# A change to a kernel

A Trainium2 kernel in raw Bass. Each change is traced through the code before it is run; then its result is given, and at the end why.

## The inputs

From the reference program:

~~~python
kernel_name = 'mk_decoder_preln_d2_seqx_r8_4beb38'
~~~

The reference program's inputs, by name, type and shape:

~~~text
x: float32 [4, 256, 256]
ctx_512: float32 [4, 1601, 64]
L0_attn_Wk: float32 [256, 256]
L0_attn_Wv: float32 [256, 256]
L0_attn_Wr: float32 [256, 256]
L0_attn_Wo: float32 [256, 256]
L0_attn_time_decay: float32 [16, 16]
L0_attn_time_first: float32 [16, 16]
L0_xattn_Wq: float32 [2048, 256]
L0_xattn_w_kc_q: float32 [16, 128, 192]
L0_xattn_w_kc_kv: float32 [16, 128, 64]
L0_xattn_W_qr: float32 [16, 192, 64]
L0_xattn_W_kr: float32 [16, 64, 64]
L0_xattn_Wo: float32 [256, 2048]
L0_ffn_gate_weight: float32 [8, 256]
L0_ffn_w1: float32 [8, 256, 256]
L0_ffn_w2: float32 [8, 256, 256]
L1_attn_w_qkv: float32 [3072, 256]
L1_attn_w_o: float32 [256, 2048]
L1_attn_qn_g: float32 [128]
L1_attn_qn_b: float32 [128]
L1_attn_kn_g: float32 [128]
L1_attn_kn_b: float32 [128]
L1_xattn_Wq: float32 [256, 256]
L1_xattn_Wkv_expand: float32 [512, 64]
L1_xattn_Wout: float32 [256, 256]
L1_ffn_router_w: float32 [16, 256]
L1_ffn_router_bias: float32 [16]
L1_ffn_Wu: float32 [16, 256, 128]
L1_ffn_Wg: float32 [16, 256, 128]
L1_ffn_Wd: float32 [16, 128, 256]
L1_ffn_Su: float32 [1, 256, 256]
L1_ffn_Sg: float32 [1, 256, 256]
L1_ffn_Sd: float32 [1, 256, 256]
~~~

## The kernel

This version passes the check below. Parts that the changes do not touch are left out, as marked.

~~~python
from contextlib import ExitStack
import numpy as np
import concourse.bass as bass
from concourse import mybir
P = 128
F32 = mybir.dt.float32
F32R = mybir.dt.float32r
BF16 = mybir.dt.bfloat16
ALU = mybir.AluOpType
ACT = mybir.ActivationFunctionType
AX = mybir.AxisListType.X
LN_EPS = 1e-5
B, T, C = 4, 256, 256
NT = B * T // P
KC = C // P
HALF = 512
L = 1601
LT = (L + P - 1) // P
LREST = L - (LT - 1) * P
D = 64
H = 16
PAIRS = H // 2
# ... lines 23 to 28 left out
class PsumBanks:
# ... lines 30 to 32 left out
        self.taken = {e: 0 for e in emptied}
# ... lines 34 to 47 left out
    def emptied(self, key):
        _, by, n = self.jobs[key]
# ... lines 50 to 54 left out
def decoder(nc, x, ctx_512, L0_attn_Wk, L0_attn_Wv, L0_attn_Wr, L0_attn_Wo, L0_attn_time_decay, L0_attn_time_first,
# ... lines 56 to 60 left out
    with ExitStack() as ctx:
        base = [nc.sbuf_base]
        def sb(name, shape, dt=F32):
            return ctx.enter_context(nc.sbuf_tensor(name, shape, dt))
        def sem(name):
            return ctx.enter_context(nc.semaphore(name))
        X = sb("X", [P, NT, C])
        ident = sb("ident", [P, P])
# ... lines 69 to 71 left out
        ones = sb("ones", [P, P])
        pool_tick = sb("pool_tick", [P, 8])
        arena = nc.sbuf_base
        room = nc.sbuf_usable_end - arena
        def at(name, offset, shape, dt=F32):
            size = int(np.prod(shape[1:])) * 4
            assert offset + size <= room, (name, offset + size, room)
            return nc.alloc_sbuf_tensor_at(name, shape, dt, offset=arena + offset)
# ... lines 80 to 83 left out
        PS = ctx.enter_context(nc.psum_tensor("PS", [P, 8 * 512], F32))
# ... lines 85 to 96 left out
        KVR = at("KVR", 91168, [P, B, LT, D])
# ... lines 98 to 100 left out
        DUP = at("DUP", 192768, [P, LT, 2 * D])
# ... lines 102 to 111 left out
        WkrT = at("WkrT", 24576, [D, H * D])
        x_woT = at("x_woT", 28672, [P, H, C])
        W1 = at("W1", 65536, [P, KC, H * QW])
        W2 = at("W2", 112672, [P, PAIRS, 2, 256])
        cosq = at("cosq", 129056, [P, 3, HALF])
        sinq = at("sinq", 135200, [P, 3, HALF])
        zc = at("zc", 141344, [P, 2, 3, HALF])
        zs = at("zs", 153632, [P, 2, 3, HALF])
        qlo = [at("qlo0", 165920, [P, HALF], F32R), at("qlo1", 199424, [P, HALF], F32R)]
# ... lines 121 to 135 stand in the diff
        f_w2 = at("f_w2", 16384, [P, E0, KC, C])
        f_rev = at("f_rev", 36352, [P, NT, E1])
        f_tri = at("f_tri", 37376, [P, P])
        f_l = at("f_l", 38400, [P, NT, E1])
# ... lines 140 to 223 left out
        q_moved = [sem("query_low_parts_moved_even"), sem("query_low_parts_moved_odd")]
# ... lines 225 to 245 left out
        phase_ended = sem("phase_ended")
# ... lines 247 to 260 left out
        wqr_shift = sem("wqr_shifted")
        q_high = sem("query_high_parts")
        dup_ready = sem("kv_duplicated")
# ... lines 264 to 280 stand in the diff
        comb_ready = sem("combine_ready")
        sq_ready = sem("squares_ready")
        m_part = sem("rotated_parts")
# ... lines 284 to 286 left out
        si_ready = sem("sums_inverted")
        sn_ready = sem("softmax_ready")
        mask_set = sem("causal_mask_ready")
# ... lines 290 to 307 stand in the diff
        def expert(w, e):
            return w[:, e, :] if len(w.shape) == 3 else w[:, e, :, :].rearrange("p k i -> p (k i)")
        A_UNITS = [(b, g, st) for b in range(B) for g in range(HKV) for st in range(2)]
# ... lines 311 to 313 left out
        def ended(eng, n):
            eng.drain().then_inc(phase_ended, 1)
            eng.wait_ge(phase_ended, 4 * (n + 1))
        @block.tensor
        def _(pe):
# ... lines 319 to 323 left out
            def mm(o, a, b, start=True, stop=True, **kw):
                return nc.tensor.matmul(o, a, b, start=start, stop=stop, **kw)
# ... lines 326 to 419 left out
            def q_job(n):
# ... lines 421 to 423 left out
                for c, r in enumerate((zc, zs)):
                    mm(ps[0:64, :], W2[:, p, c, 0:64], r[:, s, 0, :], c == 0, False, skip_group_check=True)
                    mm(ps[64:128, :], W2[:, p, c, 192:256], r[:, s, 2, :], c == 0, False, skip_group_check=True)
                for c, r in enumerate((zc, zs)):
                    last = mm(ps, W2[:, p, c, 64:192], r[:, s, 1, :], False, c == 1, skip_group_check=True)
                last.then_inc(filled, 1)
            wait_ht(1)
            z_jobs(0)
            for n in range(2 * PAIRS):
                if n + 1 < 2 * PAIRS:
# ... lines 434 to 512 stand in the diff
            turn_x(2)
            ended(pe, 4)
            pe.wait_ge(moe0_loaded, 16 * 5)
# ... lines 516 to 524 left out
            def rank0():
# ... lines 526 to 528 left out
                mm(ps[:, 0:NT * E0], ones[:, :], f_pre[:, :, 0:E0], False, True).then_inc(filled, 1)
            def up0(n, it):
                e, cols = n // 2, slice(n % 2 * HALF, (n % 2 + 1) * HALF)
# ... lines 532 to 696 left out
            def up1(key, by, i, n):
                e, cols = n // 2, slice(n % 2 * HALF, (n % 2 + 1) * HALF)
# ... lines 699 to 725 left out
        def _(act):
            steps = [0]
            def link(ins):
                steps[0] += 1
                ins.then_inc(act_step, 1)
                act.wait_ge(act_step, steps[0])
# ... lines 732 to 751 left out
            nc.scalar.activation(r_dec[:, :], r_dec[:, :], ACT.Exp, scale=-1.0).then_inc(decay_exp, 1)
            link(nc.scalar.activation(r_tf[:, :], r_tf[:, :], ACT.Exp))
            ht_out(0)
            for ct in range(KC):
                for half in range(2):
                    cols = slice(half * HALF, (half + 1) * HALF)
                    act.wait_ge(*banks.emptied(("kvr", 0, ct, half)))
                    nc.scalar.activation(r_w[:, ct, cols], r_w[:, ct, cols], ACT.Exp).then_inc(w_exp, 1)
            for ct in range(KC):
                for half in range(2):
                    cols = slice(half * HALF, (half + 1) * HALF)
                    ps = banks.take(("kvr", 2, ct, half), "act")
                    act.wait_ge(*banks.filled(("kvr", 2, ct, half)))
                    nc.scalar.activation(r_sig[:, ct, cols], ps, ACT.Sigmoid).then_inc(emptied["act"], 1)
# ... lines 766 to 770 left out
            for g in range(2):
                for kc in range(KC):
                    act.wait_ge(*banks.filled(("ht", 1, g, kc)))
                    nc.scalar.activation(z_HTh[:, g, kc, :], banks.bank(("ht", 1, g, kc)), ACT.Copy).then_inc(x_high1, 1)
# ... lines 775 to 778 left out
            nc.scalar.activation(*wqr_half(1), ACT.Copy).then_inc(wqr_shift, 1)
            for g in range(2):
                copy_out(("wkr", g), WkrT[:, g * HALF:(g + 1) * HALF], lambda ps: ps[0:D, :])
# ... lines 782 to 784 left out
            for n in range(2 * PAIRS):
                p, half = n // 2, n % 2
                act.wait_ge(*banks.filled(("q", p, half)))
                for s in range(2):
                    rows = slice(s * D, (s + 1) * D)
# ... lines 790 to 837 stand in the diff
            copy_out(("gT", 0), g_T[:, 0, :], lambda ps: ps[:, 0:E0])
            copy_out(("gT", 1), g_T[:, 1, :], lambda ps: ps[:, 0:E0])
            for half in range(2):
                for kc in range(KC):
                    cols = slice(half * HALF, (half + 1) * HALF)
                    nc.scalar.activation(f_HTh[:, kc, cols], HT[2][:, kc, cols], ACT.Copy).then_inc(x_high0, 1)
            def weights_high(e):
                if e >= 3:
                    act.wait_ge(*banks.filled(("d0", 2 * e - 5, 1)))
                for i, w in enumerate((f_w1, f_w2)):
                    nc.scalar.activation(f_wh[:, e % 3, i, :], expert(w, e), ACT.Copy).then_inc(w_high0, 1)
            def gelus(n):
# ... lines 850 to 857 left out
                nc.scalar.activation(f_hh[:, n % 3, :, :], f_h[:, n % 3, :, :], ACT.Copy).then_inc(h_high0, 1)
# ... lines 859 to 861 left out
            for n in range(2 * E0):
# ... lines 863 to 865 left out
                if n == 0:
                    act.wait_ge(e_shift, 1)
                    nc.scalar.activation(f_e[:, :, 0:E0], f_b[:, :, 0:E0], ACT.Exp).then_inc(e_exp, 1)
# ... lines 869 to 881 left out
            def scaled(n):
                act.wait_ge(hinv_ready, n + 1)
                act.wait_ge(m_sum, n + 1)
                for h in range(4):
                    m1 = a_m1[:, n % 6, h * P:(h + 1) * P]
                    ins = nc.scalar.activation(m1, m1, ACT.Copy, scale=a_ss[:, n % 4, h:h + 1])
# ... lines 888 to 905 left out
            def softmax_units(tag, units, base_n, scale):
                for k in range(len(units) + 3):
                    if k < len(units):
# ... lines 909 to 914 left out
                        for i in range(st + 1):
                            ps = banks.take((tag, "s", k, i), "act")
                            for j in range(per):
                                h = i * per + j
                                ins = nc.scalar.activation(s_sc[:, k % 4, h, 0:nk], ps[:, j * nk:(j + 1) * nk], ACT.Exp,
                                                           bias=s_nb[:, k % 3, h:h + 1], scale=scale,
                                                           accum_out=s_sm[:, k % 3, h:h + 1])
# ... lines 922 to 983 left out
        def _(dve):
            steps = [0]
            def link(ins):
                steps[0] += 1
                ins.then_inc(dve_step, 1)
                dve.wait_ge(dve_step, steps[0])
# ... lines 990 to 1016 left out
            def added(tag):
                def add(t):
# ... lines 1019 to 1038 left out
            for ct in range(KC):
                for half in range(2):
                    cols = slice(half * HALF, (half + 1) * HALF)
# ... lines 1042 to 1074 left out
            for p in range(PAIRS):
                ps = banks.take(("w2", p), "dve")
                dve.wait_ge(*banks.filled(("w2", p)))
                src = ps.rearrange("p (c w) -> p c w", c=2)
# ... lines 1079 to 1081 left out
                V.tensor_copy(W2[:, p, :, 192:256], src[:, :, 192:256]).then_inc(emptied["dve"], 1)
            ended(dve, 1)
            dve.wait_ge(rope_loaded, 32)
            def rotate(n):
                p, half, s = n // 2, n % 2, n % 2
                for j in range(3):
# ... lines 1088 to 1093 left out
                    V.tensor_tensor(zs[:, s, j, :], ps, sinq[:, j, :], ALU.mult).then_inc(emptied["dve"], 1)
            def lows(n):
# ... lines 1096 to 1098 left out
                if n >= 2:
                    dve.wait_ge(q_moved[s], 32 * (n // 2))
                for i in range(2):
                    rows = slice(i * D, (i + 1) * D)
                    hi = QALL[rows, p, 2 * half:2 * half + 2, i, :].bitcast(F32)
                    ins = V.tensor_tensor(qlo[s][rows, :].rearrange("p (b t) -> p b t", b=2),
                                          ps[rows, :].rearrange("p (b t) -> p b t", b=2), hi, ALU.subtract)
                ins.then_inc(emptied["dve"], 1)
            rotate(0)
            for n in range(2 * PAIRS):
                if n + 1 < 2 * PAIRS:
# ... lines 1110 to 1165 stand in the diff
            def bcast(a, n):
                return a.unsqueeze(2).to_broadcast([P, a.shape[1], n])
            def first_choice(src, E, dst, m):
                link(V.tensor_reduce(f_mx[:, m, :], src, AX, ALU.max))
                link(V.tensor_tensor(f_v[:, :, 0:E], src, bcast(f_mx[:, m, :], E), ALU.is_equal))
                link(V.tensor_tensor(f_v[:, :, 0:E], f_v[:, :, 0:E], f_rev[:, :, 0:E], ALU.mult))
                link(V.tensor_reduce(f_mx[:, 3, :], f_v[:, :, 0:E], AX, ALU.max))
                link(V.tensor_tensor(dst, f_v[:, :, 0:E], bcast(f_mx[:, 3, :], E), ALU.is_equal))
            for half in range(2):
                for kc in range(KC):
                    cols = slice(half * HALF, (half + 1) * HALF)
                    dve.wait_ge(x_high0, KC * half + kc + 1)
                    V.tensor_tensor(f_HTl[:, kc, cols], HT[2][:, kc, cols], f_HTh[:, kc, cols].bitcast(F32),
                                    ALU.subtract).then_inc(x_low0, 1)
            def weights_low(e):
                for i, (w, wl) in enumerate(((f_w1, f_w1l), (f_w2, f_w2l))):
                    dve.wait_ge(w_high0, 2 * e + i + 1)
                    V.tensor_tensor(expert(wl, e), expert(w, e), f_wh[:, e % 3, i, :].bitcast(F32),
                                    ALU.subtract).then_inc(w_low0, 1)
# ... lines 1185 to 1191 left out
            V.tensor_tensor(f_b[:, :, 0:E0], lg, bcast(f_mx[:, 0, :], E0), ALU.subtract).then_inc(e_shift, 1)
            link(V.memset(f_pre[:, 0, :], 0.0))
            for t in range(1, NT):
                dve.wait_ge(mask_ready, t - 1) if t > 1 else None
                V.tensor_tensor(f_pre[:, t, 0:E0], f_pre[:, t - 1, 0:E0], f_oh[:, t - 1, 0:E0], ALU.add).then_inc(mask_ready, 1)
# ... lines 1197 to 1205 left out
            def weigh(key, n, e):
# ... lines 1207 to 1210 left out
                for tt in range(2):
                    t = 4 * (n % 2) + 2 * key[2] + tt
                    ins = V.scalar_tensor_tensor(X[:, t, :], ps[:, tt * C:(tt + 1) * C], f_comb[:, t, e:e + 1], X[:, t, :],
# ... lines 1214 to 1246 left out
            def parts(n):
# ... lines 1248 to 1252 left out
                src, m1, m2 = ps.rearrange("p (h d) -> p h d", h=4), m1_of(n), a_m2[:, n % 2, :].rearrange("p (h d) -> p h d", h=4)
# ... lines 1254 to 1275 left out
            def softmax_units(tag, units, base_n, scale, after):
                for k in range(len(units) + 4):
                    if k < len(units):
                        st = units[k][-1]
                        per = 4 // (st + 1)
                        for i in range(st + 1):
                            key = (tag, "s", k, i)
                            dve.wait_ge(*banks.filled(key))
                            ins = V.tensor_reduce(s_mx[:, k % 3, i * per:(i + 1) * per],
# ... lines 1285 to 1310 left out
            for half in range(2):
                for kc in range(KC):
                    cols = slice(half * HALF, (half + 1) * HALF)
# ... lines 1314 to 1349 left out
        def _(pool):
            G = nc.gpsimd
            steps = [0]
            def link(ins):
                steps[0] += 1
                ins.then_inc(pool_step, 1)
                pool.wait_ge(pool_step, steps[0])
            link(G.memset(r_ones[:, :], 1.0))
            G.memset(ones[:, :], 1.0).then_inc(ones_set, 1)
            G.memset(KVR[:, :, LT - 1, :], 0.0).then_inc(kv_cleared, 1)
# ... lines 1360 to 1366 left out
            pool.drain().then_inc(kv_roped, 1)
            ended(pool, 0)
            G.memset(W2[:, :, :, :], 0.0).then_inc(w2_cleared, 1)
            def split(p):
                w = W1[:, :, 3 * P * p:3 * P * (p + 1)]
                link(G.tensor_copy(z_w[p][0][:, :, :], w))
                G.tensor_tensor(z_w[p][1][:, :, :], w, z_w[p][0][:, :, :].bitcast(F32), ALU.subtract).then_inc(w1_split, 1)
# ... lines 1374 to 1376 left out
            def doubled(b):
                for s in range(2):
                    G.tensor_copy(DUP[:, :, s * D:(s + 1) * D], KVR[:, b, :, :]).then_inc(dup_ready, 1)
            doubled(0)
            for p in range(2, PAIRS):
                if p == PAIRS - 1:
                    pool.wait_ge(*banks.filled(("z", 0, 1, 2)))
                split(p)
# ... lines 1385 to 1419 stand in the diff
                pool.wait_ge(gqa_bcast, 16 * 6)
                gain, bias = a_gb[:, 2 * i, :], a_gb[:, 2 * i + 1, :]
                link(G.tensor_tensor(a_gc[:, i, s, :], a_cos[:, s, :], gain, ALU.mult))
                link(G.tensor_tensor(a_gs[:, i, s, 0:64], a_sin[:, s, 0:64], gain[:, 64:128], ALU.mult))
                link(G.tensor_tensor(a_gs[:, i, s, 64:128], a_sin[:, s, 64:128], gain[:, 0:64], ALU.mult))
                link(G.tensor_tensor(a_bt[:, i, s, :], a_cos[:, s, :], bias, ALU.mult))
                link(G.tensor_tensor(a_tmp[:, s, 0:64], a_sin[:, s, 0:64], bias[:, 64:128], ALU.mult))
                link(G.tensor_tensor(a_tmp[:, s, 64:128], a_sin[:, s, 64:128], bias[:, 0:64], ALU.mult))
                link(G.tensor_tensor(a_bt[:, i, s, :], a_bt[:, i, s, :], a_tmp[:, s, :], ALU.add))
                pool.drain().then_inc(tables_ready, 1)
            for n in range(2 * E0):
# ... lines 1431 to 1433 left out
                G.tensor_tensor(f_hl[:, n % 3, :, :], f_h[:, n % 3, :, :], f_hh[:, n % 3, :, :].bitcast(F32),
                                ALU.subtract).then_inc(h_low0, 1)
            ended(pool, 5)
            def rotated(n):
                pool.wait_ge(m_part, n + 1)
                G.tensor_tensor(a_m1[:, n % 6, :], a_m1[:, n % 6, :], a_m2[:, n % 2, :], ALU.add).then_inc(m_sum, 1)
            def biased(n):
# ... lines 1441 to 1443 left out
                G.tensor_tensor(m1, m1, a_bt[:, i, s, :].unsqueeze(1).to_broadcast([P, 4, P]), ALU.add).then_inc(qk_ready, 1)
# ... lines 1445 to 1450 left out
            G.memset(y_v[:, :, :, :, :], 0.0).then_inc(v_cleared, 1)
            def over_sums(n, unit, base_n):
                nk = P * (unit[-1] + 1)
                pool.wait_ge(si_ready, base_n + n + 1)
                for h in range(4):
                    ins = G.tensor_scalar(s_sc[:, n % 4, h, 0:nk], s_sc[:, n % 4, h, 0:nk], s_ri[:, n % 4, h:h + 1], 1.0,
# ... lines 1457 to 1461 left out
            def masked_keys(k, heads=range(8)):
                ct, b = k // B, k % B
                for h in heads:
                    ins = G.tensor_scalar(y_km[:, b, ct, h, :], y_kr[:, ct, b * T:(b + 1) * T], y_hm[:, h:h + 1], 1.0,
# ... lines 1466 to 1485 left out
            for n in range(2 * E1X):
# ... lines 1487 to 1489 left out
                G.tensor_tensor(m_hl[:, n % 3, :], m_h[:, n % 3, :], m_hh[:, n % 3, :].bitcast(F32), ALU.subtract).then_inc(h_low, 1)
            ended(pool, 9)
        @block.sync
        def _(sp):
            xv = x.rearrange("b (t p) c -> (b t) p c", p=P)
            ov = out.rearrange("b (t p) c -> (b t) p c", p=P)
            sp.dma_start(ident[:, :], ident_c).then_inc(consts_loaded, 16)
# ... lines 1497 to 1505 left out
            for b in range(B):
                whole = (LT - 1) * P
                sp.dma_start(KVR[:, b, 0:LT - 1, :], ctx_512[b, 0:whole, :].rearrange("(t p) d -> p t d", p=P)).then_inc(kv_loaded, 16)
                sp.dma_start(KVR[0:LREST, b, LT - 1, :], ctx_512[b, whole:L, :]).then_inc(kv_loaded, 16)
# ... lines 1510 to 1519 left out
            for n in range(2 * PAIRS):
                p, half, s = n // 2, n % 2, n % 2
                sp.wait_ge(*banks.emptied(("q", p, half)))
                for i in range(2):
# ... lines 1524 to 1529 stand in the diff
            sp.dma_start(f_tri[:, :], tri_c).then_inc(moe0_loaded, 16)
            sp.dma_start(f_w1[:, :, :, :], L0_ffn_w1.rearrange("e (k p) i -> p e k i", p=P)).then_inc(moe0_loaded, 16)
            sp.dma_start(f_w2[:, :, :, :], L0_ffn_w2.rearrange("e (k p) i -> p e k i", p=P)).then_inc(moe0_loaded, 16)
            sp.dma_start(a_nat[:, :, :], L1_attn_w_qkv.rearrange("(o p) c -> p o c", p=P)).then_inc(gqa_loaded, 16)
            sp.dma_start(a_wo[:, :, :], L1_attn_w_o.rearrange("(o p) k -> p o k", p=P)).then_inc(gqa_loaded, 16)
            sp.wait_ge(phase_ended, 4 * 5)
            sp.dma_start(a_cos[:, :, :], cos1_c).then_inc(gqa_bcast, 16)
            sp.dma_start(a_sin[:, :, :], sin1_c).then_inc(gqa_bcast, 16)
            for i, a in enumerate((L1_attn_qn_g, L1_attn_qn_b, L1_attn_kn_g, L1_attn_kn_b)):
                sp.dma_start(a_gb[:, i, :], a.partition_broadcast(P)).then_inc(gqa_bcast, 16)
            sp.wait_ge(phase_ended, 4 * 6)
# ... lines 1541 to 1545 left out
            for b in range(B):
                sp.dma_start(y_lat[:, 2 * b:2 * b + 2, :], ctx_512[b, 0:T, :].rearrange("(t p) d -> p t d", p=P)).then_inc(lat_loaded, 16)
# ... lines 1548 to 1561 left out
            sp.wait_ge(phase_ended, 4 * 10)
# ... lines 1563 to 1565 left out
def shape_constants():
# ... lines 1567 to 1573 left out
    half = QW // 2
# ... lines 1575 to 1580 left out
    rows = lambda t: t.reshape(LT, P, D).transpose(1, 0, 2)
# ... lines 1582 to 1586 left out
    rows = lambda t: np.concatenate([t, t], -1).reshape(2, P, P).transpose(1, 0, 2)
# ... lines 1588 to 1600 left out
def kernel(**inputs):
# ... lines 1602 to 1608 left out
    for name in _INS + _CONSTS:
        a = _np.ascontiguousarray(inputs[name] if name in inputs else consts[name])
        arrays[f"in_{name}_dram"] = a
        args.append(nc.dram_tensor(f"in_{name}_dram", a.shape, _mybir.dt.from_np(a.dtype), kind="ExternalInput").ap())
    for i, (shape, dtype) in enumerate(_OUTS):
        dt = _mybir.dt.from_np(_np.dtype(dtype))
        args.append(nc.dram_tensor(f"out_{i}_dram", shape, dt, kind="ExternalOutput").ap())
# ... lines 1616 to 1619 left out
~~~

## The check

Each version is built for the chip and then run in the instruction-level simulator with its race detector on. The run must end, and the outputs must be finite and agree with the reference within bounds. A version can fail by a data race, a semaphore race, a deadlock, NaN or inf, wrong values, a read of memory that it has not written, or a refusal by the build. The simulator fills memory that was never written with NaN and refuses most reads of bytes that still belong to an earlier tile.

## Change 1, to the kernel above

~~~diff
--- before.py
+++ after.py
@@ -121,15 +121,17 @@
         QALL = at("QALL", 0, [P, PAIRS, B, 2, T], F32R)
         z_w = [[at(f"z_w{p}{i}", 8192 * (p or PAIRS - 1) + 3072 * i, [P, KC, 3 * P], F32R) for i in range(2)] for p in range(PAIRS)]
         z_HTh, z_HTl = at("z_HTh", 176384, [P, 2, KC, HALF], F32R), at("z_HTl", 168192, [P, 2, KC, HALF], F32R)
-        KH = [at("KH0", 65536, [P, L + 1], F32R), at("KH1", 80576, [P, L + 1], F32R)]
-        KL = [at("KL0", 71968, [P, L + 1], F32R), at("KL1", 104480, [P, L + 1], F32R)]
-        SC = [[at(f"S{s}{h}", 112672 + 6432 * (2 * s + h), [P, L]) for h in range(2)] for s in range(2)]
-        PT = at("PT", 138432, [P, 2, LT, P])
+        KH = [at("KH0", 65536, [P, L + 1], F32R), at("KH1", 78400, [P, L + 1], F32R)]
+        KL = [at("KL0", 71968, [P, L + 1], F32R), at("KL1", 145152, [P, L + 1], F32R)]
+        PWS = at("PWS", 104480, [P, 15 * HALF])
+        PW = [PWS[:, 2 * HALF * c:2 * HALF * (c + 1)] for c in range(6)] + [PWS[:, 14 * HALF:15 * HALF]]
+        ACC = PWS[:, 12 * HALF:14 * HALF]
+        LATE = PWS[:, 10 * HALF:14 * HALF].rearrange("p (k c) -> p k c", k=4)
+        QM = [at(f"QM{i}", 135200 + 2048 * i, [P, HALF], F32R) for i in range(2)]
+        WS = [at(f"WS{i}", 139296 + 2048 * i, [P, HALF]) for i in range(2)]
+        pm = [at(f"pm{i}", 143392 + 128 * i, [P, 2, 2, 4]) for i in range(2)]
+        nm = [at(f"nm{i}", 143456 + 32 * i, [P, 4]) for i in range(2)]
         CTX = at("CTX", 151744, [P, PAIRS, B * T])
-        QC = [at(f"QC{s}", 78400 + 1024 * s, [P, 2, P], F32R) for s in range(2)]
-        mx = at("mx", 80448, [P, 2, 2, 2])
-        sm = at("sm", 80512, [P, 2, 2])
-        ri = at("ri", 80544, [P, 2, 2])
         g_nat = at("g_nat", 34816, [E0, C])
         g_T = at("g_T", 35840, [P, KC, E0])
         f_w1 = at("f_w1", 0, [P, E0, KC, C])
@@ -264,17 +266,21 @@
         kt_full = sem("keys_turned")
         kh_ready = sem("key_high_parts")
         kl_ready = sem("key_low_parts")
-        qc_ready = sem("query_tile_ready")
-        sc_full = sem("scores_filled")
-        sc_out = sem("scores_emptied")
-        p_exp = sem("probs_exponentiated")
-        p_rec = sem("prob_sums_inverted")
-        p_norm = sem("probs_normalised")
-        t_full = sem("turned_filled")
-        t_act = sem("turned_emptied_by_act")
-        t_dve = sem("turned_emptied_by_dve")
-        av_full = sem("context_filled")
-        av_out = sem("context_emptied")
+        rows_set = sem("key_pads_set")
+        qh_moved = [sem(f"query_high_rows_moved_{i}") for i in range(2)]
+        nat_full = sem("plain_scores_filled")
+        nat_read = sem("plain_scores_reduced")
+        mx_ready = sem("query_maxima_ready")
+        mt_full = sem("query_maxima_turned")
+        qm_ready = sem("maximum_rows_ready")
+        st_full = sem("turned_scores_filled")
+        p_ready = sem("weights_exponentiated")
+        ctx_part = sem("context_chunks_added")
+        ctx_read = sem("context_moved_out")
+        acc_step = sem("weights_added_by_pool")
+        sum_ready = sem("weight_sums_by_key_ready")
+        sum_full = sem("weight_sums_filled")
+        norm_done = sem("context_normalised")
         mask_ready = sem("expert_choice_ready")
         e_shift = sem("logits_shifted")
         e_exp = sem("logits_exponentiated")
@@ -290,18 +296,28 @@
         tables_ready = sem("head_rotation_tables_ready")
         m_scaled = sem("rotated_scaled")
         hinv_ready = sem("head_deviations_inverted")
-        TURNED_BY_ACT, TURNED_BY_DVE = (0, 1, 2, 4, 5, 6), (3, 7)
-        def turn_bank(r):
-            return PS[:, (4 + r % 3) * 512:(5 + r % 3) * 512]
-        def turned_out(tile_n, r):
-            by, taken = (t_act, TURNED_BY_ACT) if r in TURNED_BY_ACT else (t_dve, TURNED_BY_DVE)
-            return by, len(taken) * tile_n + taken.index(r) + 1
-        def before(b, v, k):
-            if not isinstance(v, int) or v >= k:
-                return b, v - k
-            return (b - 1, v - k + 2 * PAIRS) if b > 0 else None
-        def turned_part(r):
-            return (P, 4 * (r % 4), 4) if r % 4 < 3 else (LREST, 12, 1)
+        UNITS = B * PAIRS
+        CHUNKS = 7
+        G_ALL = UNITS * CHUNKS
+        LEAD = 9
+        ADDS = 4
+        SLOTS = range(-LEAD, G_ALL + 13)
+        MISC = PS[:, 7 * 512:8 * 512]
+        CTX_BANK = PS[:, 6 * 512:7 * 512]
+        def due(g, after):
+            u, r = divmod(g - after, CHUNKS)
+            return u if r == 0 and 0 <= u < UNITS else None
+        def keys_due(g):
+            u, c = divmod(g, CHUNKS)
+            b, q = divmod(u - 2, PAIRS)
+            return (b + 1, q) if c == 1 and 0 <= q < 4 and 0 <= b < B - 1 else None
+        def key_bank(b, q):
+            n = 7 if b else (7, 4, 5, 6)[q]
+            return PS[:, n * 512:(n + 1) * 512]
+        def plain_bank(n):
+            return (4, 0, 2)[n % 3] if n < CHUNKS else 4
+        def context_at(g):
+            return [k for k in (g - 2, g - 1) if g % 2 and 0 <= k < G_ALL]
         def wqr_half(s):
             swapped, plain = (w[:, :].rearrange("r (h s i) -> r h s i", h=H, s=2) for w in (WqrS, WqrT))
             return swapped[:, :, s, :], plain[:, :, 1 - s, :]
@@ -434,79 +450,96 @@
                     z_jobs(n + 1)
                 q_job(n)
             ended(pe, 2)
-            def keys(b):
+            misc_users = []
+            def misc_taken(sem_read, value):
+                if misc_users:
+                    pe.wait_ge(*misc_users[-1])
+                misc_users.append((sem_read, value))
+            def keys(b, q):
                 pe.wait_ge(dup_ready, 2 * (b + 1))
-                for g in range(4):
-                    if b > 0 and g < 3:
-                        pe.wait_ge(*turned_out(16 * b - 3, (6, 7, 5)[g]))
-                    if g == 3:
-                        pe.wait_ge(kl_ready, 4 * b + 1)
-                    for i, lt in enumerate(range(4 * g, min(4 * g + 4, LT))):
-                        w = P if lt < LT - 1 else LREST
-                        last = nc.tensor.transpose(turn_bank(g)[:, i * P:i * P + w], DUP[0:w, lt, :], ident[0:w, 0:w])
-                    last.then_inc(kt_full, 1)
-            def scores(b, v, st, hd):
-                pe.wait_ge(qc_ready, 16 * b + v + 1)
-                n = 2 * (16 * b + v) + hd
-                for half, chunks in enumerate((((0, 512), (512, 1024)), ((1024, 1536), (1536, L + 1)))):
-                    if not isinstance(n, int) or n > 0:
-                        pe.wait_ge(sc_out, 2 * n - 1 + half)
-                    for a, z in chunks:
-                        mm(PS[:, a:z], QC[st][:, hd, :], KH[b % 2][:, a:z], True, False)
-                        last = mm(PS[:, a:z], QC[st][:, hd, :], KL[b % 2][:, a:z], False, True)
-                    last.then_inc(sc_full, 1)
-            def turns(b, v, st, hd):
-                pe.wait_ge(p_norm, 2 * (16 * b + v) + hd + 1)
-                for i in range(4):
-                    r = 4 * hd + i
-                    if r >= 3:
-                        pe.wait_ge(*turned_out(16 * b + v, r - 3))
-                    elif isinstance(v, int) and v == 14 and b + 1 < B:
-                        pe.wait_ge(kl_ready, 4 * (b + 1) + (4, 2, 3)[r])
-                    elif not isinstance(v, int) or 16 * b + v > 0:
-                        pe.wait_ge(*turned_out(16 * b + v - 1, (6, 7, 5)[r]))
-                    ps = turn_bank(r)
-                    for c, lt in enumerate(range(4 * i, min(4 * i + 4, LT))):
-                        w = P if lt < LT - 1 else LREST
-                        last = nc.tensor.transpose(ps[0:w, c * P:(c + 1) * P], SC[st][hd][:, lt * P:lt * P + w], ident[:, :])
-                    last.then_inc(t_full, 1)
-            def context(b, v, st):
-                pe.wait_ge(t_act, len(TURNED_BY_ACT) * (16 * b + v + 1))
-                pe.wait_ge(t_dve, len(TURNED_BY_DVE) * (16 * b + v + 1))
-                if not isinstance(v, int) or 16 * b + v > 0:
-                    pe.wait_ge(av_out, 16 * b + v)
-                for lt in range(LT):
+                misc_taken(kl_ready, 4 * b + q + 1) if b or q == 0 else None
+                ps = key_bank(b, q)
+                for i, lt in enumerate(range(4 * q, min(4 * q + 4, LT))):
                     w = P if lt < LT - 1 else LREST
-                    for hd in range(2):
-                        last = mm(PS[hd * D:(hd + 1) * D, 3584 + st * P:3584 + (st + 1) * P],
-                                  KVR[0:w, b, lt, :], PT[0:w, hd, lt, :], lt == 0, lt == LT - 1)
-                last.then_inc(av_full, 1)
-            def tile(b, v, st):
-                last, used = before(b, v, 1), before(b, v, 2)
-                scores(b, v, st, 0)
-                if used:
-                    context(*used, st)
-                if last:
-                    turns(*last, 1 - st, 0)
-                scores(b, v, st, 1)
-                if last:
-                    turns(*last, 1 - st, 1)
-            keys(0)
-            for b in range(B):
-                pe.wait_ge(kl_ready, 4 * (b + 1))
-                tile(b, 0, 0)
-                tile(b, 1, 1)
-                with pe.Fori(1, PAIRS - 1) as j:
-                    tile(b, 2 * j, 0)
-                    tile(b, 2 * j + 1, 1)
-                tile(b, 14, 0)
-                if b + 1 < B:
-                    keys(b + 1)
-                tile(b, 15, 1)
-            context(B - 1, 14, 0)
-            for hd in range(2):
-                turns(B - 1, 15, 1, hd)
-            context(B - 1, 15, 1)
+                    last = nc.tensor.transpose(ps[:, i * P:i * P + w], DUP[0:w, lt, :], ident[0:w, 0:w])
+                last.then_inc(kt_full, 1)
+            def plain_scores(n):
+                u, i = divmod(n, CHUNKS)
+                b, p = divmod(u, PAIRS)
+                if n == 0:
+                    pe.wait_ge(rows_set, 1)
+                    for s in range(2):
+                        pe.wait_ge(q_moved[s], 32 * PAIRS)
+                if n >= CHUNKS:
+                    pe.wait_ge(nat_read, n)
+                elif n >= 3:
+                    pe.wait_ge(nat_read, n - 2)
+                if i == 0 and p == 0:
+                    pe.wait_ge(kl_ready, 4 * (b + 1))
+                for h in range(2):
+                    ps = PS[:, (plain_bank(n) + h) * 512:(plain_bank(n) + h + 1) * 512]
+                    for st in range(2) if i == 6 else (i // 3,):
+                        a, z = (0, HALF) if i < 6 else (st * P, st * P + 66)
+                        k0 = 3 * HALF if i == 6 else i % 3 * HALF
+                        last = mm(ps[:, a:z], QALL[h * D:(h + 1) * D, p, b, h, st * P:(st + 1) * P],
+                                  KH[b % 2][h * D:(h + 1) * D, k0:k0 + z - a])
+                last.then_inc(nat_full, 1)
+            def turn_maxima(u):
+                pe.wait_ge(mx_ready, u + 1)
+                misc_taken(qm_ready, u + 1)
+                nc.tensor.transpose(MISC[0:4, 0:P], nm[u % 2][:, :], ident[:, :]).then_inc(mt_full, 1)
+            def turned_scores(g):
+                u, c = divmod(g, CHUNKS)
+                b, p = divmod(u, PAIRS)
+                if c == 0:
+                    pe.wait_ge(qh_moved[u % 2], 32 * (u // 2 + 1))
+                    pe.wait_ge(qm_ready, u + 1)
+                if g >= 2:
+                    pe.wait_ge(p_ready, g - 1)
+                for j in range(2 if c < 6 else 1):
+                    lt = 2 * c + j
+                    w = P if c < 6 else LREST + 1
+                    n = 2 * (g % 2) + j
+                    ps = PS[0:w, n * 512:(n + 1) * 512]
+                    mm(ps, KH[b % 2][:, lt * P:lt * P + w], QALL[:, p, b, :, :], True, False)
+                    last = mm(ps, KL[b % 2][0:68, lt * P:lt * P + w], QM[u % 2][0:68, :], False, True)
+                last.then_inc(st_full, 1)
+            def context(g):
+                u, c = divmod(g, CHUNKS)
+                b = u // PAIRS
+                pe.wait_ge(p_ready, g + 1)
+                if c == 0 and u > 0:
+                    pe.wait_ge(ctx_read, u)
+                for j in range(2 if c < 6 else 1):
+                    lt = 2 * c + j
+                    w = P if c < 6 else LREST
+                    for h in range(2):
+                        last = mm(CTX_BANK[h * D:(h + 1) * D, 0:T], KVR[0:w, b, lt, :],
+                                  PW[c][0:w, j * HALF + h * T:j * HALF + (h + 1) * T], lt == 0, lt == LT - 1)
+                last.then_inc(ctx_part, 1)
+            def weight_sums(u):
+                pe.wait_ge(sum_ready, u + 1)
+                misc_taken(norm_done, u + 1)
+                for h in range(2):
+                    mm(MISC[h * D:(h + 1) * D, 0:T], ones[:, 0:D], WS[u % 2][:, h * T:(h + 1) * T], True, False)
+                for h in range(2):
+                    last = mm(MISC[h * D:(h + 1) * D, 0:T], ones[0:LREST, 0:D], PW[6][0:LREST, h * T:(h + 1) * T], False, True)
+                last.then_inc(sum_full, 1)
+            for q in range(4):
+                keys(0, q)
+            for g in SLOTS:
+                if due(g, -1) is not None:
+                    turn_maxima(due(g, -1))
+                if 0 <= g < G_ALL:
+                    turned_scores(g)
+                if 0 <= g + LEAD < G_ALL:
+                    plain_scores(g + LEAD)
+                for k in context_at(g):
+                    context(k)
+                if keys_due(g):
+                    keys(*keys_due(g))
+                if due(g, 11) is not None:
+                    weight_sums(due(g, 11))
             ended(pe, 3)
             for t in range(NT):
                 out_product(("xo", t), [(CTX[:, p, t * P:(t + 1) * P], U[:, p, :]) for p in range(PAIRS)])
@@ -790,48 +823,38 @@
                     src = banks.bank(("q", p, half))[rows, :].rearrange("p (b t) -> p b t", b=2)
                     nc.scalar.activation(QALL[rows, p, 2 * half:2 * half + 2, s, :], src, ACT.Copy).then_inc(q_high, 1)
             ended(act, 2)
-            def keys(b):
-                for g in range(4):
-                    act.wait_ge(kt_full, 4 * b + g + 1)
-                    w = min(HALF, L - g * HALF)
-                    nc.scalar.activation(KH[b % 2][:, g * HALF:g * HALF + w], turn_bank(g)[:, 0:w], ACT.Copy).then_inc(kh_ready, 1)
-            def exps(b, v, st, hd):
-                act.wait_ge(sc_out, 2 * (2 * (16 * b + v) + hd + 1))
-                nc.scalar.activation(SC[st][hd][:, :], SC[st][hd][:, :], ACT.Exp, bias=mx[:, st, hd, 1:2], scale=-1.0,
-                                     accum_out=sm[:, st, hd:hd + 1]).then_inc(p_exp, 1)
-            def turned(b, v, groups):
-                for r in groups:
-                    act.wait_ge(t_full, 8 * (16 * b + v) + r + 1)
-                    if r == 0 and (not isinstance(v, int) or 16 * b + v > 0):
-                        act.wait_ge(av_full, 16 * b + v)
-                    rows, lt, n = turned_part(r)
-                    nc.scalar.activation(PT[0:rows, r // 4, lt:lt + n, :], turn_bank(r)[0:rows, 0:n * P], ACT.Copy).then_inc(t_act, 1)
-            def context(b, j, v, st):
-                act.wait_ge(av_full, 16 * b + v + 1)
-                nc.scalar.activation(CTX[:, j, (2 * b + st) * P:(2 * b + st + 1) * P],
-                                     PS[:, 3584 + st * P:3584 + (st + 1) * P], ACT.Copy).then_inc(av_out, 1)
-            def tile(b, v, st, used_j):
-                last, used = before(b, v, 1), before(b, v, 2)
-                exps(b, v, st, 0)
-                if used:
-                    context(used[0], used_j, used[1], st)
-                if last:
-                    turned(*last, TURNED_BY_ACT)
-                exps(b, v, st, 1)
-            keys(0)
-            for b in range(B):
-                tile(b, 0, 0, PAIRS - 1)
-                tile(b, 1, 1, PAIRS - 1)
-                with act.Fori(1, PAIRS - 1) as j:
-                    tile(b, 2 * j, 0, bass.ds(j - 1, 1))
-                    tile(b, 2 * j + 1, 1, bass.ds(j - 1, 1))
-                tile(b, 14, 0, PAIRS - 2)
-                if b + 1 < B:
-                    keys(b + 1)
-                tile(b, 15, 1, PAIRS - 2)
-            context(B - 1, PAIRS - 1, 14, 0)
-            turned(B - 1, 15, TURNED_BY_ACT)
-            context(B - 1, PAIRS - 1, 15, 1)
+            def keys(b, q):
+                act.wait_ge(kt_full, 4 * b + q + 1)
+                w = min(HALF, L - q * HALF)
+                nc.scalar.activation(KH[b % 2][:, q * HALF:q * HALF + w], key_bank(b, q)[:, 0:w], ACT.Copy).then_inc(kh_ready, 1)
+            def weights(g):
+                u, c = divmod(g, CHUNKS)
+                act.wait_ge(st_full, g + 1)
+                if u > 0:
+                    act.wait_ge(ctx_part, g - CHUNKS + 1)
+                    if c <= ADDS:
+                        act.wait_ge(acc_step, ADDS * (u - 1) + max(c, 1))
+                    elif c == 5:
+                        act.wait_ge(sum_ready, u)
+                    else:
+                        act.wait_ge(sum_full, u)
+                n = 2 * (g % 2)
+                rows, w = (P, 2 * HALF) if c < 6 else (LREST, HALF)
+                nc.scalar.activation(PW[c][0:rows, :], PS[0:rows, n * 512:n * 512 + w], ACT.Exp).then_inc(p_ready, 1)
+            def context_out(u):
+                b, p = divmod(u, PAIRS)
+                act.wait_ge(ctx_part, CHUNKS * (u + 1))
+                nc.scalar.activation(CTX[:, p, b * T:(b + 1) * T], CTX_BANK[:, 0:T], ACT.Copy).then_inc(ctx_read, 1)
+            for q in range(4):
+                keys(0, q)
+            for g in SLOTS:
+                if 0 <= g < G_ALL:
+                    weights(g)
+                for k in context_at(g):
+                    if k % CHUNKS == CHUNKS - 1:
+                        context_out(k // CHUNKS)
+                if keys_due(g):
+                    keys(*keys_due(g))
             ended(act, 3)
             turned_norm(2)
             ended(act, 4)
@@ -1110,56 +1133,62 @@
                     rotate(n + 1)
                 lows(n)
             ended(dve, 2)
-            def keys(b):
-                for g in range(4):
-                    dve.wait_ge(kh_ready, 4 * b + g + 1)
-                    w = min(HALF, L - g * HALF)
-                    cols = slice(g * HALF, g * HALF + w)
-                    V.tensor_tensor(KL[b % 2][:, cols], turn_bank(g)[:, 0:w], KH[b % 2][:, cols].bitcast(F32), ALU.subtract).then_inc(kl_ready, 1)
-            def scores_out(b, v, st, hd):
-                n = 2 * (16 * b + v) + hd
-                for half, (a, z) in enumerate(((0, 1024), (1024, L))):
-                    dve.wait_ge(sc_full, 2 * n + half + 1)
-                    if half == 0 and (not isinstance(v, int) or 16 * b + v >= 2):
-                        dve.wait_ge(t_full, 8 * (16 * b + v - 2) + 4 * hd + 4)
-                    if half == 1:
-                        dve.wait_ge(sc_out, 2 * n + 1)
-                    V.tensor_scalar(SC[st][hd][:, a:z], PS[:, a:z], -1.0, mx[:, st, hd, 0:1] if half else None,
-                                    ALU.mult, ALU.min, accum_out=mx[:, st, hd, half:half + 1]).then_inc(sc_out, 1)
-            def invert(b, v, st, hd):
-                dve.wait_ge(p_exp, 2 * (16 * b + v) + hd + 1)
-                V.reciprocal(ri[:, st, hd:hd + 1], sm[:, st, hd:hd + 1]).then_inc(p_rec, 1)
-            def turned(b, v, groups):
-                for r in groups:
-                    dve.wait_ge(t_full, 8 * (16 * b + v) + r + 1)
-                    if r == TURNED_BY_DVE[0] and (not isinstance(v, int) or 16 * b + v > 0):
-                        dve.wait_ge(av_full, 16 * b + v)
-                    rows, lt, n = turned_part(r)
-                    V.tensor_copy(PT[0:rows, r // 4, lt:lt + n, :], turn_bank(r)[0:rows, 0:n * P]).then_inc(t_dve, 1)
-            def tile(b, v, st):
-                last = before(b, v, 1)
-                scores_out(b, v, st, 0)
-                if last:
-                    invert(*last, 1 - st, 1)
-                invert(b, v, st, 0)
-                if last:
-                    turned(*last, TURNED_BY_DVE[:1])
-                scores_out(b, v, st, 1)
-                if last:
-                    turned(*last, TURNED_BY_DVE[1:])
-            keys(0)
-            for b in range(B):
-                tile(b, 0, 0)
-                tile(b, 1, 1)
-                with dve.Fori(1, PAIRS - 1) as j:
-                    tile(b, 2 * j, 0)
-                    tile(b, 2 * j + 1, 1)
-                tile(b, 14, 0)
-                if b + 1 < B:
-                    keys(b + 1)
-                tile(b, 15, 1)
-            invert(B - 1, 15, 1, 1)
-            turned(B - 1, 15, TURNED_BY_DVE)
+            def keys(b, q):
+                dve.wait_ge(kh_ready, 4 * b + q + 1)
+                w = min(HALF, L - q * HALF)
+                cols = slice(q * HALF, q * HALF + w)
+                V.tensor_tensor(KL[b % 2][0:D, cols], key_bank(b, q)[0:D, 0:w], KH[b % 2][0:D, cols].bitcast(F32),
+                                ALU.subtract).then_inc(kl_ready, 1)
+            def maxima(n):
+                u, i = divmod(n, CHUNKS)
+                dve.wait_ge(nat_full, n + 1)
+                if i == 0 and u >= 2:
+                    dve.wait_ge(mx_ready, u - 1)
+                k = plain_bank(n)
+                src = PS[:, k * 512:(k + 2) * 512].rearrange("p (h c) -> p h c", h=2)
+                if i < 6:
+                    ins = V.tensor_reduce(pm[u % 2][:, :, i // 3, i % 3], src, AX, ALU.max)
+                else:
+                    src = src[:, :, 0:2 * P].rearrange("p h (s c) -> p h s c", s=2)[:, :, :, 0:LREST]
+                    ins = V.tensor_reduce(pm[u % 2][:, :, :, 3], src, AX, ALU.max)
+                ins.then_inc(nat_read, 1)
+                if i == 6:
+                    dve.wait_ge(nat_read, n + 1)
+                    V.tensor_reduce(nm[u % 2][:, :].rearrange("p (h s) -> p h s", h=2), pm[u % 2][:, :, :, :], AX, ALU.max,
+                                    negate=True).then_inc(mx_ready, 1)
+            def maximum_rows(u):
+                dve.wait_ge(mt_full, u + 1)
+                if u >= 2:
+                    dve.wait_ge(st_full, CHUNKS * (u - 1))
+                V.tensor_tensor(QM[u % 2][64:68, :].rearrange("p (j t) -> p j t", j=4),
+                                MISC[0:4, 0:P].unsqueeze(1).to_broadcast([4, 4, P]),
+                                ident[0:4, 0:4].unsqueeze(2).to_broadcast([4, 4, P]), ALU.mult).then_inc(qm_ready, 1)
+            def key_sums(u):
+                dve.wait_ge(acc_step, ADDS * (u + 1))
+                dve.wait_ge(p_ready, CHUNKS * u + 6)
+                if u >= 2:
+                    dve.wait_ge(sum_full, u - 1)
+                V.tensor_reduce(WS[u % 2][:, :], LATE[:, :, :].rearrange("p k c -> p c k"), AX, ALU.add).then_inc(sum_ready, 1)
+            def normalised(u):
+                b, p = divmod(u, PAIRS)
+                dve.wait_ge(sum_full, u + 1)
+                link(V.reciprocal(MISC[:, 0:T], MISC[:, 0:T]))
+                dve.wait_ge(ctx_read, u + 1)
+                out_ = CTX[:, p, b * T:(b + 1) * T]
+                V.tensor_tensor(out_, out_, MISC[:, 0:T], ALU.mult).then_inc(norm_done, 1)
+            for q in range(4):
+                keys(0, q)
+            for g in SLOTS:
+                if due(g, -1) is not None:
+                    maximum_rows(due(g, -1))
+                if due(g, 12) is not None:
+                    normalised(due(g, 12))
+                if 0 <= g + LEAD < G_ALL:
+                    maxima(g + LEAD)
+                if keys_due(g):
+                    keys(*keys_due(g))
+                if due(g, 9) is not None:
+                    key_sums(due(g, 9))
             ended(dve, 3)
             turned_norm(2, added("xo"))
             ended(dve, 4)
@@ -1385,35 +1414,23 @@
             ended(pool, 2)
             for k in (*KH, *KL):
                 link(G.memset(k[:, L:L + 1].bitcast(F32), 0.0))
-            def query(b, j, v, st):
-                if not isinstance(v, int) or 16 * b + v >= 2:
-                    pool.wait_ge(sc_full, 4 * (16 * b + v - 1))
-                G.tensor_copy(QC[st][:, :, :], QALL[:, j, b, :, st * P:(st + 1) * P]).then_inc(qc_ready, 1)
-            def norm(b, v, st, hd):
-                pool.wait_ge(p_rec, 2 * (16 * b + v) + hd + 1)
-                G.tensor_tensor(pool_tick[:, 2 * st + hd:2 * st + hd + 1], ones[:, 0:1], ones[:, 0:1], ALU.mult)
-                G.tensor_scalar(SC[st][hd][:, :], SC[st][hd][:, :], ri[:, st, hd:hd + 1], 1.0,
-                                ALU.mult, ALU.mult).then_inc(p_norm, 1)
-            def tile(b, j, v, st):
-                norm(b, v, st, 0)
-                if not isinstance(v, int):
-                    query(b, j, v + 2, st)
-                elif b + 1 < B:
-                    query(b + 1, 0, v - 14, st)
-                norm(b, v, st, 1)
-            pool.wait_ge(q_moved[0], 32 * PAIRS)
-            pool.wait_ge(q_moved[1], 32 * PAIRS)
-            query(0, 0, 0, 0)
-            query(0, 0, 1, 1)
-            for b in range(B):
-                if b + 1 < B:
+            for k in KL:
+                link(G.memset(k[64:68, :].bitcast(F32), 1.0))
+            pool.drain().then_inc(rows_set, 1)
+            def added_up(u):
+                for i in range(ADDS):
+                    pool.wait_ge(p_ready, CHUNKS * u + i + 2)
+                    if i == 0 and u > 0:
+                        pool.wait_ge(sum_ready, u)
+                    if i > 0:
+                        pool.wait_ge(acc_step, ADDS * u + i)
+                    G.tensor_tensor(ACC[:, :], PW[0][:, :] if i == 0 else ACC[:, :], PW[i + 1][:, :], ALU.add).then_inc(acc_step, 1)
+            for u in range(UNITS):
+                b, p = divmod(u, PAIRS)
+                if p == 1 and b + 1 < B:
                     pool.wait_ge(kt_full, 4 * (b + 1))
                     doubled(b + 1)
-                with pool.Fori(0, PAIRS - 1) as j:
-                    tile(b, bass.ds(j + 1, 1), 2 * j, 0)
-                    tile(b, bass.ds(j + 1, 1), 2 * j + 1, 1)
-                tile(b, None, 14, 0)
-                tile(b, None, 15, 1)
+                added_up(u)
             ended(pool, 3)
             ended(pool, 4)
             def head_tables(i, s):
@@ -1524,6 +1541,16 @@
                     o = slice((1 - i) * D, (2 - i) * D)
                     sp.dma_start(QALL[o, p, 2 * half:2 * half + 2, i, :].bitcast(F32),
                                  qlo[s][i * D:(i + 1) * D, :].bitcast(F32).rearrange("p (b t) -> p b t", b=2)).then_inc(q_moved[s], 16)
+            for s in range(2):
+                sp.wait_ge(q_moved[s], 32 * PAIRS)
+            sp.wait_ge(phase_ended, 4 * 3)
+            for u in range(UNITS):
+                b, p = divmod(u, PAIRS)
+                if u >= 2:
+                    sp.wait_ge(st_full, CHUNKS * (u - 1))
+                for h in range(2):
+                    sp.dma_start(QM[u % 2][0:D, h * T:(h + 1) * T].bitcast(F32),
+                                 QALL[h * D:(h + 1) * D, p, b, h, :].bitcast(F32)).then_inc(qh_moved[u % 2], 16)
             sp.wait_ge(phase_ended, 4 * 4)
             sp.dma_start(g_nat[:, :], L0_ffn_gate_weight).then_inc(moe0_loaded, 16)
             sp.dma_start(f_rev[:, :, :], rev_c).then_inc(moe0_loaded, 16)
~~~

### Trace

1. Hunks in order.
- Allocations: KH1 moves to 78400, KL1 to 145152. New are PWS (104480, 15·HALF; views PW[0..6], ACC, LATE), QM (135200), WS (139296), pm (143392+128i) and nm (143456+32i). SC, PT, QC, mx, sm and ri go.
- Semaphores: fifteen declarations, rows_set to norm_done, replace eleven.
- Helpers: 32 units of 7 chunks, LEAD 9, MISC = bank 7, CTX_BANK = bank 6, key_bank, plain_bank, due, context_at.
- PE: keys, plain_scores, turn_maxima, turned_scores (banks 0-3), context, weight_sums.
- ACT: keys, weights, context_out.
- DVE: keys (rows 0:64 only), maxima, maximum_rows, key_sums, normalised.
- Pool: KL rows 64:68 set to 1.0, added_up, doubled.
- SP: DMAs from QALL into QM rows 0:64.

2. Byte ranges.
- KH0 65536-71944, KL0 71968-78376, KH1 78400-84808; KVR 91168 + 4·13·64·4 = 104480.
- PWS 104480 + 30720 = 135200; QM ends 139296; WS ends 143392.
- KL1 145152-151560, below CTX at 151744.
- pm[i] is 2·2·4·4 = 64 bytes: pm0 143392-143456, pm1 143520-143584. nm[i] is 16 bytes: nm0 143456-143472, nm1 143488-143504. No overlap among live tensors.
- LATE spans 10·HALF to 14·HALF, which is PW[5] plus ACC, as key_sums intends.

3. Start on PSUM.
- keys(0,q) use banks 7,4,5,6. plain_scores(0) writes banks 4,5 after `pe.wait_ge(kl_ready, 4 * (b + 1))`, and kl_ready follows kh_ready, so both readers are done. Bank 6 is first written by context, later still.
- plain_bank(0..6) = 4,0,2,4,0,2,4; n ≥ 3 waits nat_read ≥ n-2, which means maxima(n-3) has left the same banks. From n = 7 the wait is nat_read ≥ n.
- turned_scores(0) writes banks 0,1 after qm_ready ≥ 1. That follows mx_ready 1, which follows `dve.wait_ge(nat_read, n + 1)` at n = 6, so the prologue reads of banks 0-3 are complete.

4. MISC. Every PE user passes misc_taken. Order: keys(0,0) (kl_ready 1), turn_maxima(0) at g = -1 (qm_ready 1), turn_maxima(1) at g = 6, weight_sums(0) at g = 11 (norm_done 1), turn_maxima(2) at g = 13, keys(1,0) at g = 15, weight_sums(1) at g = 18. DVE issues normalised(0) at g = 12, before maximum_rows(2) at g = 13, and keys(1,0) at g = 15. Each wait is met by an earlier DVE slot. ACT's read in keys precedes kl_ready.

5. PW reuse. weights(g) overwrites PW[c] after ctx_part ≥ g-6, which is context(g-7) done. Pool reads PW[0] and PW[1] at i = 0 and PW[c] at i = c-1; `ADDS * (u - 1) + max(c, 1)` matches. PW[5] waits sum_ready ≥ u, PW[6] waits sum_full ≥ u. weights(13) needs sum_full 1, raised at PE slot 11. ACC is rewritten after `pool.wait_ge(sum_ready, u)`. WS waits sum_full ≥ u-1.

6. Is there a cycle? key_sums(0) at DVE slot 9 needs acc_step 4 and p_ready 6, both from ACT slots ≤ 5. weights(12) needs sum_ready 1, from DVE slot 9. context(7), in PE slot 9, needs ctx_read 1; ACT's context_at(7) = [5,6] issues context_out(0), needing ctx_part 7 from PE slot 7. For u = 1, context(13) and context(14) both fall in slot 15; ACT issues context_out(1) after weights(15), which needs st_full 16, raised before those contexts. The last trip, context(223), lies in slot 225; normalised(31) lies at 229, below 237. No cycle appears.

7. Key buffers. keys_due gives keys(b+1,q) at g = 7(8b+2+q)+1. KH[(b+1)%2] was last read for batch b-1, by turned_scores up to g = 56b-1. ACT's keys follows weights(g) with its st_full wait, which covers those reads; DVE's KL write follows kh_ready. doubled(b+1) waits kt_full 4(b+1) and is issued at unit 8b+1, before PE needs it at unit 8b+2.

8. QM rows 0:64. SP waits st_full ≥ 7(u-1), all of turned_scores of unit u-2. Each parity semaphore has one unit's two DMAs in flight, since unit u+2 is issued only after PE has passed the wait for 32(u//2+1). No ambiguous wait arises. The layout writes h·T columns with the high parts of head h, covering all 512 columns.

9. Rows 64:68. Pool sets KL[64:68] to 1.0 after the pad memset, and DVE's keys no longer write those rows. rows_set is awaited at plain_scores(0). The pad column L of KL rows 0:64 is disjoint from DVE's columns 0:L. QM[64:68] block j holds nm row j on partition 64+j, with nm ordered (h s), matching columns h·256+s·128. The sum over four rows adds minus the maximum once per column. KL rows 68:128 stay unwritten but only 0:68 are read.

10. Legality of maximum_rows. The output starts at partition 64, one input is PSUM at partition 0, the other SBUF at partition 0. The Trainium skill ("VectorE: DVE Perf Modes") states that the back end compares start partitions of the SBUF inputs; only one exists here, so that refusal does not apply. Only one tensor input is in PSUM. Whether the output may start in another quadrant is not stated as a rule, though that page's held() model treats output and input quadrants separately. The float32r writers of QM are a DVE op with F32R output and a bitcast DMA, and the source values are already-rounded high parts.

11. Row tiles in plain_scores. h = 0 uses partitions 0:64 and h = 1 uses 64:128, different row tiles, written to banks k and k+1: separate banks. At i = 6 both st matmuls share a bank and row tile, each start and stop with no accumulation; widths are 66 from k0 = 1536, ending at 1602 = L+1. maxima reads only 0:LREST = 65, all written. In turned_scores the 128-row and 68-row matmuls both start at partition 0 and accumulate in one bank; the c = 6 output of 66 partitions is covered by both, and ACT reads 65.

12. Accumulation bits. The Trainium skill ("PSUM — Partial Sum Buffer") states that a first matmul clears bits per bank and quadrant. In context and weight_sums the two heads use partitions 0:64 and 64:128, separate quadrants. No other matmul enters bank 6 during a unit. The two weight_sums groups are opened together without skip_group_check; the replaced context code interleaved heads likewise, and disjoint quadrants make it sound.

13. Same-engine neighbours. normalised links the reciprocal before its use. pm is read after the nat_read wait and rewritten after mx_ready ≥ u-1. Is nm[u%2] rewritten while PE's turn_maxima(u-2) reads it? maxima(7u+6) sits at slot 7u-3; DVE passed `dve.wait_ge(mt_full, u + 1)` for unit u-1 at slot 7u-8, which closes it. Banks 2(g%2) are rewritten after p_ready ≥ g-1. context_out reads bank 6 while normalised uses bank 7.

14. Values. QALL holds high rows and moved low rows; with KH duplicated, the first matmul gives (hi+lo)·Khi, and the second adds hi·Klo minus the maximum. The maximum from high parts cancels in normalisation, because numerator and sum use the same weights. Sums cover PW[0..4] through ACC, PW[5] through LATE and PW[6] directly. The old Exp gave exp(s - max) at unit scale, as does the new one.

15. Weighing. No certain fault is found. The riskiest new access is the reuse of MISC, closed by `pe.wait_ge(*misc_users[-1])`. Residual risk lies in builder checks on maximum_rows, the 66-column and 68-row float32r operands, and instruction count. The forecast is a pass.

Verdict before the run: it passes the check (chance of passing: 66 in 100).

### Result

The version passed the check. It also gave the right result on a Trainium2 chip.

## Why change 1 passed

A near version read memory that it had not written, or went out of bounds:

~~~text
RuntimeError: Attempt to read data for sbuf tensor LATE_122 (id: 86) accessed memory that's potentially conflicting with
  - PW5_119 (line 79, 
~~~

From that version to this one:

~~~diff
--- before.py
+++ after.py
@@ -124,7 +124,8 @@
         KH = [at("KH0", 65536, [P, L + 1], F32R), at("KH1", 78400, [P, L + 1], F32R)]
         KL = [at("KL0", 71968, [P, L + 1], F32R), at("KL1", 145152, [P, L + 1], F32R)]
-        PW = [at(f"PW{c}", 104480 + 4096 * c, [P, 2 * HALF]) for c in range(6)] + [at("PW6", 133152, [P, HALF])]
-        ACC = at("ACC", 129056, [P, 2 * HALF])
-        LATE = at("LATE", 124960, [P, 4, HALF])
+        PWS = at("PWS", 104480, [P, 15 * HALF])
+        PW = [PWS[:, 2 * HALF * c:2 * HALF * (c + 1)] for c in range(6)] + [PWS[:, 14 * HALF:15 * HALF]]
+        ACC = PWS[:, 12 * HALF:14 * HALF]
+        LATE = PWS[:, 10 * HALF:14 * HALF].rearrange("p (k c) -> p k c", k=4)
         QM = [at(f"QM{i}", 135200 + 2048 * i, [P, HALF], F32R) for i in range(2)]
         WS = [at(f"WS{i}", 139296 + 2048 * i, [P, HALF]) for i in range(2)]
~~~

The place most exposed is key_sums, which reads `LATE[:, :, :].rearrange("p k c -> p c k")`. No instruction writes under the name LATE. Its bytes come from ACT's Exp into PW[5] and Pool's adds into ACC.

Both versions use the same addresses: PW5 at 104480 + 4096·5 = 124960, ACC at 129056, and LATE over 124960-133152. The waits `dve.wait_ge(acc_step, ADDS * (u + 1))` and `dve.wait_ge(p_ready, CHUNKS * u + 6)` order the read after both writers, and the allocation hunk does not touch them.

In the near version `at("LATE", 124960, [P, 4, HALF])` was a tensor of its own. The message refuses the read of LATE_122 as conflicting with PW5_119; it is cut off there, and ACC likely follows. The deciding rule comes from the check and the message, not from a skill page: most reads are refused where the bytes were last written under another tensor's name.

`PWS = at("PWS", 104480, [P, 15 * HALF])` closes this. PW, ACC and LATE become slices of one tensor, so writers and reader share one name. With the same bytes and waits, the near version would likely compute the same values on a chip (not run).

The trace in hindsight. Steps 3 to 8 and 13 carried the forecast; their slots, banks and semaphore values recount correctly. Step 6 misplaces one producer: acc_step 4 comes not from ACT but from Pool's added_up, after p_ready 5. The actual risk was only brushed: step 2 saw that LATE is "PW[5] plus ACC" but never asked under which name those bytes are written, and step 15 named MISC as riskiest instead.

Step 9's "KL rows 68:128 stay unwritten" is false for column L = 1601, which Pool's memset zeroes on all 128 partitions.

Step 2's "No overlap among live tensors" rested on left-out allocations, U among them. Step 12 leaned partly on the replaced code. The pass and the chip result settle the doubts on maximum_rows, the 66-column and 68-row operands and instruction count.

To carry over. Where a raw Bass kernel places SBUF tensors by offset and one read is meant to span buffers written separately, check that reader and writers are slices of one allocated tensor. A read through a second name that no instruction wrote, over bytes written under other names, is in most cases refused by the simulator even when semaphores order the read.
